# Layer-normalised causal attention plus top-one-routed expert feed-forward, with residual

A Trainium2 kernel in Tile, and a series of changes to it. Each change is traced through the code, then its result is given.

The kernel handles 4096 tokens as eight groups of 512, each held in its own `xs[g]` tile, and splits most operands into a high and a low half so that TensorE can work in 16-bit types. `prepare(g)` normalises a group, transposes it by DMA, computes expert affinities and writes a second normalised copy to `x2_d`; `scores`, `attend` and `project` perform causal softmax attention with PSUM accumulation. `route()` assigns every token a slot in 39 tiles of 128 rows, eight of them fixed to one expert each and 31 whose expert is read at run time from `esi`. The expert steps are a software pipeline of `gather`, `turn`, `weigh`, `layer1`, `layer2` and `scatter`, interleaved in the code with the attention steps, and `collect` finally adds the scattered rows to `xs[g]`. Semaphores and slot releases come from the tracked reads and writes of each tile.

## The reference

~~~python
import numpy as np
import jax
import jax.numpy as jnp
def _softmax(x, axis=-1):
    return jax.nn.softmax(x, axis=axis)
def _gelu(x):
    return jax.nn.gelu(x, approximate=True)
def _silu(x):
    return jax.nn.silu(x)
def _sigmoid(x):
    return jax.nn.sigmoid(x)
def _layernorm(x, axis=-1, eps=1e-05):
    m = jnp.mean(x, axis=axis, keepdims=True)
    v = jnp.var(x, axis=axis, keepdims=True)
    return (x - m) / jnp.sqrt(v + eps)
def _scatter_add(tgt, idx, src, axis=0):
    return tgt.at[idx].add(src)
def _segment_sum(src, seg, n):
    return jax.ops.segment_sum(src, seg, n)
kernel_name = 'mk_prb_d1_jaxref_r8_dc11f1'
def setup_inputs(seed: int=0):
    np.random.seed(seed)
    _w = jnp.asarray
    def _L0_attn_setup():
        import jax, jax.numpy as jnp
        import numpy as np
        D_MODEL = 128
        SCALE = float(np.sqrt(D_MODEL))
        key = jax.random.key(seed)
        k1, k2, k3 = jax.random.split(key, 3)
        input_data = jax.random.normal(k1, (4, 256, D_MODEL), dtype=jnp.float32)
        qk = jax.random.normal(k2, (D_MODEL, D_MODEL), dtype=jnp.float32) / SCALE
        ov = jax.random.normal(k3, (D_MODEL, D_MODEL), dtype=jnp.float32) / SCALE
        return {'input_data': input_data, 'qk': qk, 'ov': ov}
    _L0_attn_in = _L0_attn_setup()
    def _L0_ffn_setup():
        import jax, jax.numpy as jnp
        import numpy as np
        B, S, D, F, E = (8, 128, 128, 512, 8)
        EPS = 1e-05
        key = jax.random.key(seed)
        ks = jax.random.split(key, 4)
        s = 0.02
        return {'input_features': jax.random.normal(ks[0], (B, S, D), jnp.float32), 'centroids': jax.random.normal(ks[1], (E, D), jnp.float32) * 0.1, 'ln_g': jnp.ones((E, D), jnp.float32), 'ln_b': jnp.zeros((E, D), jnp.float32), 'w1': jax.random.normal(ks[2], (E, D, F), jnp.float32) * s, 'b1': jnp.zeros((E, F), jnp.float32), 'w2': jax.random.normal(ks[3], (E, F, D), jnp.float32) * s, 'b2': jnp.zeros((E, D), jnp.float32)}
    _L0_ffn_in = _L0_ffn_setup()
    _d = {'L0_attn_input_data': _L0_attn_in['input_data'], 'L0_attn_qk': _L0_attn_in['qk'], 'L0_attn_ov': _L0_attn_in['ov'], 'L0_ffn_centroids': _L0_ffn_in['centroids'], 'L0_ffn_ln_g': _L0_ffn_in['ln_g'], 'L0_ffn_ln_b': _L0_ffn_in['ln_b'], 'L0_ffn_w1': _L0_ffn_in['w1'], 'L0_ffn_b1': _L0_ffn_in['b1'], 'L0_ffn_w2': _L0_ffn_in['w2'], 'L0_ffn_b2': _L0_ffn_in['b2']}
    _x0 = _d['L0_attn_input_data']
    _d['L0_attn_input_data'] = jax.random.normal(jax.random.fold_in(jax.random.key(seed), 1), (2, 2048, 128), dtype=_x0.dtype)
    del _x0
    return _d
def reference(L0_attn_input_data, L0_attn_qk, L0_attn_ov, L0_ffn_centroids, L0_ffn_ln_g, L0_ffn_ln_b, L0_ffn_w1, L0_ffn_b1, L0_ffn_w2, L0_ffn_b2):
    def _L0_attn_ref(input_data, qk, ov):
        import jax, jax.numpy as jnp
        import numpy as np
        D_MODEL = 128
        SCALE = float(np.sqrt(D_MODEL))
        S = input_data.shape[1]
        scores = jnp.einsum('bsd,de,bte->bst', input_data, qk, input_data) / SCALE
        causal = jnp.tril(jnp.ones((S, S), dtype=bool))
        scores = jnp.where(causal, scores, -jnp.inf)
        attn = jax.nn.softmax(scores, axis=-1)
        return jnp.einsum('bst,btd,de->bse', attn, input_data, ov)
    def _L0_ffn_ref(input_features, centroids, ln_g, ln_b, w1, b1, w2, b2):
        import jax, jax.numpy as jnp
        import numpy as np
        B, S, D, F, E = (8, 128, 128, 512, 8)
        EPS = 1e-05
        x = input_features.reshape(-1, D)
        aff = jax.lax.stop_gradient(x @ centroids.T)
        eid = jnp.argmax(aff, axis=-1)
        alpha = jax.nn.sigmoid(jnp.sum(x * centroids[eid], axis=-1, keepdims=True))
        mu = jnp.mean(x, axis=-1, keepdims=True)
        var = jnp.mean((x - mu) ** 2, axis=-1, keepdims=True)
        xn = (x - mu) * jax.lax.rsqrt(var + EPS)
        xln = xn * ln_g[eid] + ln_b[eid]
        onehot = jax.nn.one_hot(eid, E, dtype=x.dtype)
        ffn = jnp.zeros_like(x)
        for e in range(E):
            h = jax.nn.relu(xln @ w1[e] + b1[e])
            ffn = ffn + onehot[:, e:e + 1] * (h @ w2[e] + b2[e])
        out = x + alpha * ffn
        return out.reshape(input_features.shape)
    x = L0_attn_input_data
    xn = _layernorm(x, axis=-1)
    x = x + _L0_attn_ref(xn, L0_attn_qk, L0_attn_ov) + _L0_ffn_ref(xn, L0_ffn_centroids, L0_ffn_ln_g, L0_ffn_ln_b, L0_ffn_w1, L0_ffn_b1, L0_ffn_w2, L0_ffn_b2)
    return x
_drawn_inputs = setup_inputs
def setup_inputs(seed=0):
    import zlib
    import numpy as np
    out = dict(_drawn_inputs(seed))
    spreads = {'L0_ffn_ln_g': (1.0, 0.6),
     'L0_ffn_ln_b': (0.0, 2.0),
     'L0_ffn_b1': (0.0, 0.635),
     'L0_ffn_b2': (0.0, 0.1)}
    factors = {}
    for name, (base, spread) in spreads.items():
        noise = np.random.default_rng([zlib.crc32(name.encode()), seed]).standard_normal(out[name].shape)
        drawn = base * np.exp(spread * noise) if base else spread * noise
        out[name] = jnp.asarray(drawn.astype(out[name].dtype))
    for name, factor in factors.items():
        out[name] = (out[name] * factor).astype(out[name].dtype)
    return out
~~~

## The kernel

This version passes the check below.

~~~python
from contextlib import ExitStack
import concourse.bass as bass
import concourse.tile as tile
from concourse import mybir
from concourse.masks import make_causal_mask, make_identity
from concourse._compat import with_exitstack
F32 = mybir.dt.float32
F16 = mybir.dt.float16
BF16 = mybir.dt.bfloat16
I32 = mybir.dt.int32
AF = mybir.ActivationFunctionType
ALU = mybir.AluOpType
AX = mybir.AxisListType
EPS = 1e-5
EXPONENT = 0x7F800000
@with_exitstack
def kernel_body(
    ctx: ExitStack,
    tc: tile.TileContext,
    x: bass.AP,
    qk: bass.AP,
    ov: bass.AP,
    centroids: bass.AP,
    ln_g: bass.AP,
    ln_b: bass.AP,
    w1: bass.AP,
    b1: bass.AP,
    w2: bass.AP,
    b2: bass.AP,
    out: bass.AP,
):
    nc = tc.nc
    B, S, D = x.shape
    E, _, F = w1.shape
    P = 128
    GT = 4
    G = GT * P
    NG = B * S // G
    GB = S // G
    NT = B * S // P
    NTOK = B * S
    NFC = F // P
    NDYN = NT - 1
    NTILE = E + NDYN
    W = 4 * F
    assert D == P and S % G == 0 and F == 512 and S <= 2048 and E == 8 and NT == 32
    XS = 1.0
    X2S = 1.0
    PS = 1.0
    const = ctx.enter_context(tc.tile_pool(name="const", bufs=1))
    whole = ctx.enter_context(tc.tile_pool(name="whole", bufs=NG))
    two = ctx.enter_context(tc.tile_pool(name="two", bufs=2))
    big = ctx.enter_context(tc.tile_pool(name="big", bufs=5))
    small = ctx.enter_context(tc.tile_pool(name="small", bufs=4))
    ps_mm = ctx.enter_context(tc.tile_pool(name="ps_mm", bufs=3, space=bass.MemoryType.PSUM))
    ps_sc = ctx.enter_context(tc.tile_pool(name="ps_sc", bufs=2, space=bass.MemoryType.PSUM))
    ps_o = ctx.enter_context(tc.tile_pool(name="ps_o", bufs=1, space=bass.MemoryType.PSUM))
    x2_d = nc.dram_tensor("x2_rows", (NTOK, 2 * D), F16, kind="Internal").ap()
    y_d = nc.dram_tensor("y_rows", (NTOK, D), F32, kind="Internal").ap()
    x_t = x.rearrange("b (g j p) d -> (b g) p j d", j=GT, p=P)
    out_t = out.rearrange("b (g j p) d -> (b g) p j d", j=GT, p=P)
    x2_t = x2_d.rearrange("(g j p) d -> g p j d", j=GT, p=P)
    y_t = y_d.rearrange("(g j p) d -> g p j d", j=GT, p=P)
    def flat(t):
        return t.rearrange("p a b -> p (a b)")
    def C(name, shape, dtype=F32):
        return const.tile(shape, dtype, tag=name, name=name)
    xs = [whole.tile([P, GT, D], F32, tag="x", name=f"x_{g}") for g in range(NG)]
    qk_sb = C("qk_sb", [P, D])
    cen = C("cen", [E, D])
    lnr = C("lnr", [E, 2, D])
    b1_sb = C("b1_sb", [E, F])
    b2_sb = C("b2_sb", [E, D])
    ov_sb = C("ov_sb", [P, D])
    nc.sync.dma_start(out=xs[0], in_=x_t[0])
    nc.scalar.dma_start(out=qk_sb, in_=qk)
    nc.scalar.dma_start(out=cen, in_=centroids)
    nc.sync.dma_start(out=xs[1], in_=x_t[1])
    nc.scalar.dma_start(out=lnr[:, 0, :], in_=ln_g)
    nc.scalar.dma_start(out=lnr[:, 1, :], in_=ln_b)
    nc.scalar.dma_start(out=b1_sb, in_=b1)
    nc.scalar.dma_start(out=b2_sb, in_=b2)
    nc.scalar.dma_start(out=ov_sb, in_=ov)
    raw = []
    for k in range(E // 2):
        t = big.tile([P, 8, G], F16, tag="pT", name=f"raw_{k}")
        raw.append(t.rearrange("p a b -> p (a b)").bitcast(F32).rearrange("p (e h f) -> p e h f", e=2, h=2))
    nc.sync.dma_start(out=xs[2], in_=x_t[2])
    for e in range(E):
        r = raw[e // 2][:, e % 2]
        nc.sync.dma_start(out=r[:, 0, :], in_=w1[e])
        nc.sync.dma_start(
            out=r[:, 1, :].rearrange("p (c d) -> p c d", c=NFC),
            in_=w2[e].rearrange("(c p) d -> p c d", p=P),
        )
        if e % 2 == 1 and 3 + e // 2 < NG:
            nc.sync.dma_start(out=xs[3 + e // 2], in_=x_t[3 + e // 2])
    nc.sync.dma_start(out=xs[7], in_=x_t[7])
    ident = C("ident", [P, P])
    make_identity(nc, ident)
    onesf = C("onesf", [P, P])
    nc.gpsimd.memset(onesf, 1.0)
    minus_half = C("minus_half", [P, 2 * E])
    nc.gpsimd.memset(minus_half, -0.5)
    cmask = two.tile([P, P], F32, tag="tmpc", name="cmask")
    make_causal_mask(nc, cmask, mask_val=-1.0e30)
    identb = C("identb", [P, P], BF16)
    nc.scalar.copy(identb, ident)
    cmaskb = C("cmaskb", [P, P], BF16)
    nc.scalar.copy(cmaskb, cmask)
    onesb = C("onesb", [P, P], BF16)
    nc.gpsimd.memset(onesb, 1.0)
    def iota(name, shape, pattern, base=0, mult=0, dtype=F32):
        t = C(name, shape, dtype)
        nc.gpsimd.iota(
            t, pattern, base=base, channel_multiplier=mult, allow_small_or_imprecise_dtypes=True
        )
        return t
    tri = C("tri", [P, P], BF16)
    nc.gpsimd.affine_select(
        tri, onesb, pattern=[[1, P]], compare_op=ALU.is_gt, fill=0.0, base=0, channel_multiplier=-1
    )
    before = C("before", [NT, NT, E], BF16)
    nc.gpsimd.affine_select(
        before,
        onesb[0:NT, 0:1].unsqueeze(2).to_broadcast([NT, NT, E]),
        pattern=[[1, NT], [0, E]],
        compare_op=ALU.is_gt,
        fill=0.0,
        base=0,
        channel_multiplier=-1,
    )
    rev = iota("rev", [P, NT, E], [[0, NT], [-1, E]], base=E)
    cols = iota("cols", [P, P], [[1, P]], dtype=F16)
    tilenum = iota("tilenum", [P, NTILE], [[1, NTILE]], dtype=F16)
    tok = C("tok", [P, NT], F16)
    for h, (lo, base) in enumerate(((0, -NTOK // 2), (NT // 2, 1))):
        nc.gpsimd.iota(
            tok[:, lo : lo + NT // 2],
            [[P, NT // 2]],
            base=base,
            channel_multiplier=1,
            allow_small_or_imprecise_dtypes=True,
        )
    eP = iota("eP", [P, E], [[P, E]])
    ePrev = iota("ePrev", [P, E], [[-P, E]], base=(E - 1) * P)
    dynnum = iota("dynnum", [P, NDYN], [[1, NDYN]])
    lower = C("lower", [P, E, E])
    nc.gpsimd.affine_select(
        lower,
        onesf[:, 0 : E * E].rearrange("p (a b) -> p a b", a=E),
        pattern=[[1, E], [-1, E]],
        compare_op=ALU.is_gt,
        fill=0.0,
        base=0,
        channel_multiplier=0,
    )
    rowi = iota("rowi", [96, 1], [[0, 1]], mult=1, dtype=I32)
    nc.vector.tensor_scalar(rowi, rowi, 31, None, ALU.bitwise_and)
    rowf = C("rowf", [96, 1])
    nc.vector.tensor_copy(rowf, rowi)
    def mm(name, shape=None, dtype=F32):
        return ps_mm.tile(shape or [P, G], dtype, tag="mm", name=name)
    def pow2(dst, squares, n, factor, name):
        t = small.tile([P, n], F32, tag="pw", name=f"pw_{name}")
        nc.gpsimd.tensor_tensor(t, squares, minus_half[:, 0:n], ALU.pow)
        nc.vector.tensor_scalar(t.bitcast(I32), t.bitcast(I32), EXPONENT, None, ALU.bitwise_and)
        nc.vector.tensor_scalar(dst, t, factor, None, ALU.mult)
    tr = mm("ps_tr0")
    nc.tensor.transpose(tr[:, 0:E], cen, ident[:E, :E])
    cT = C("cT", [P, E])
    nc.vector.tensor_copy(cT, tr[:, 0:E])
    sq = small.tile([P, 2], F32, tag="sq", name="sq")
    junk = flat(two.tile([P, GT, D], F32, tag="xn2", name="junk_qk"))
    nc.scalar.activation(junk[:, 0:D], qk_sb, AF.Square, accum_out=sq[:, 0:1])
    nc.scalar.activation(junk[:, 0:E], cT, AF.Square, accum_out=sq[:, 1:2])
    nrm = mm("ps_nrm0")
    nc.tensor.matmul(nrm[:, 0:2], lhsT=onesf, rhs=sq, start=True, stop=True)
    sqs = small.tile([P, 2], F32, tag="sqs", name="sqs")
    nc.vector.tensor_scalar(sqs, nrm[:, 0:2], 130.0, 1e-30, ALU.mult, ALU.max)
    s_qc = C("s_qc", [P, 2])
    pow2(s_qc, sqs, 2, 1024.0, "qc")
    inv_qc = C("inv_qc", [P, 2])
    nc.vector.reciprocal(inv_qc, s_qc)
    sscale = C("sscale", [P, 1])
    nc.vector.tensor_scalar(
        sscale, inv_qc[:, 0:1], 1.0 / (XS * XS * float(D) ** 0.5), None, ALU.mult
    )
    nascale = C("nascale", [P, 1])
    nc.vector.tensor_scalar(nascale, inv_qc[:, 1:2], -1.0 / XS, None, ALU.mult)
    qks = C("qks", [P, 2, D], F16)
    nc.scalar.activation(qks[:, 0, :], qk_sb, AF.Copy, scale=s_qc[:, 0:1])
    nc.vector.scalar_tensor_tensor(
        qks[:, 1, :], qk_sb, s_qc[:, 0:1], qks[:, 0, :], ALU.mult, ALU.subtract
    )
    cTs = C("cTs", [P, 2, E], F16)
    nc.vector.tensor_scalar(cTs[:, 0, :], cT, s_qc[:, 1:2], None, ALU.mult)
    nc.vector.scalar_tensor_tensor(
        cTs[:, 1, :], cT, s_qc[:, 1:2], cTs[:, 0, :], ALU.mult, ALU.subtract
    )
    ovs = C("ovs", [P, D])
    nc.scalar.mul(ovs, ov_sb, 1.0 / (PS * XS))
    v, xnT, qT = ([None] * NG for _ in range(3))
    aff = C("aff", [P, NT, E])
    def moments(g):
        st = small.tile([P, GT, 6], F32, tag="st", name=f"st_{g}")
        mv = small.tile([P, GT, 2], F32, tag="mv", name=f"mv_{g}")
        for j in range(GT):
            nc.vector.bn_stats(st[:, j, :], xs[g][:, j, :])
        for j in range(GT):
            nc.vector.bn_aggr(mv[:, j, :], st[:, j, :])
        ve = small.tile([P, 2, GT], F32, tag="ve", name=f"ve_{g}")
        var = mv[:, :, 1:2].rearrange("p j o -> p (j o)")
        nc.vector.tensor_scalar(ve[:, 0, :], var, EPS, None, ALU.add)
        nc.vector.tensor_scalar(ve[:, 1, :], var, 1.0 + EPS, EPS * EPS, ALU.mult, ALU.add)
        rstd = small.tile([P, 2, GT], F32, tag="rstd", name=f"rstd_{g}")
        nc.gpsimd.tensor_tensor(flat(rstd), flat(ve), minus_half[:, 0 : 2 * GT], ALU.pow)
        return mv, rstd
    def normalize(g, dst, mv, rstd):
        for j in range(GT):
            nc.vector.tensor_scalar(
                dst[:, j, :],
                xs[g][:, j, :],
                mv[:, j, 0:1],
                rstd[:, j : j + 1],
                ALU.subtract,
                ALU.mult,
            )
    def prepare(g):
        xn = two.tile([P, GT, D], F32, tag="xn", name=f"xn_{g}")
        mv, rstd = moments(g)
        normalize(g, xn, mv, rstd[:, 0, :])
        v[g] = whole.tile([P, 2, GT, D], F16, tag="v", name=f"v_{g}")
        nc.scalar.copy(v[g][:, 0], xn)
        nc.gpsimd.tensor_tensor(v[g][:, 1], xn, v[g][:, 0], ALU.subtract)
        xnT[g] = whole.tile([P, 2, G], F16, tag="xnT", name=f"xnT_{g}")
        nc.sync.dma_start(
            out=xnT[g].rearrange("p h (j q) -> p (h j) q", j=GT),
            in_=v[g].rearrange("p h j d -> p (h j d)"),
            transpose=True,
        )
        pa = mm(f"ps_a_{g}", [P, GT, 2, E])
        for j in range(GT):
            nc.tensor.matmul(
                flat(pa[:, j]),
                lhsT=xnT[g][:, 0, j * P : (j + 1) * P],
                rhs=flat(cTs),
                start=True,
                stop=False,
            )
            nc.tensor.matmul(
                pa[:, j, 0, :],
                lhsT=xnT[g][:, 1, j * P : (j + 1) * P],
                rhs=cTs[:, 0, :],
                start=False,
                stop=True,
            )
        af = aff[:, g * GT : (g + 1) * GT, :]
        nc.vector.tensor_copy(af, pa[:, :, 0, :])
        nc.vector.tensor_tensor(af, af, pa[:, :, 1, :], ALU.add)
        xn2 = two.tile([P, GT, D], F32, tag="xn2", name=f"xn2_{g}")
        normalize(g, xn2, mv, rstd[:, 1, :])
        x2 = two.tile([P, GT, 2, D], F16, tag="x2", name=f"x2_{g}")
        nc.scalar.copy(x2[:, :, 0, :], xn2)
        nc.gpsimd.tensor_tensor(x2[:, :, 1, :], xn2, x2[:, :, 0, :], ALU.subtract)
        nc.sync.dma_start(out=x2_t[g], in_=x2.rearrange("p j h d -> p j (h d)"))
        nc.gpsimd.tensor_tensor(xs[g], xs[g], xn, ALU.add)
    def queries(g):
        pq = mm(f"ps_q_{g}")
        for i, (a, b) in enumerate(((0, 0), (0, 1), (1, 0))):
            nc.tensor.matmul(
                pq, lhsT=qks[:, a, :], rhs=xnT[g][:, b, :], start=i == 0, stop=i == 2
            )
        qT[g] = two.tile([P, 2, G], F16, tag="qT", name=f"qT_{g}")
        nc.scalar.copy(qT[g][:, 0, :], pq)
        nc.vector.tensor_tensor(qT[g][:, 1, :], pq, qT[g][:, 0, :], ALU.subtract)
    wres = C("wres", [P, E, W], F16)
    brow = C("brow", [96, F + D], BF16)
    inv_y = C("inv_y", [P, E])
    def weights():
        tr = mm("ps_tr1")
        nc.tensor.transpose(tr[:, 0:E], lnr[:, 0, :], ident[:E, :E])
        nc.tensor.transpose(tr[:, E : 2 * E], lnr[:, 1, :], ident[:E, :E])
        lnT = C("lnT", [P, 2, E])
        nc.vector.tensor_copy(lnT, tr[:, 0 : 2 * E].rearrange("p (a e) -> p a e", a=2))
        ssq = C("ssq", [P, 5, E])
        nc.vector.memset(ssq[:, 4, :], 0.0)
        for e in range(E):
            for h in range(2):
                junk = flat(two.tile([P, GT, D], F32, tag="xn2", name=f"junk_{e}_{h}"))
                nc.scalar.activation(
                    junk,
                    raw[e // 2][:, e % 2, h, :],
                    AF.Square,
                    accum_out=ssq[:, 2 * h, e : e + 1],
                )
        g2 = small.tile([P, E], F32, tag="g2", name="g2")
        nc.vector.tensor_tensor(g2, lnT[:, 0, :], lnT[:, 0, :], ALU.mult)
        nc.vector.tensor_tensor(ssq[:, 1, :], ssq[:, 0, :], g2, ALU.mult)
        nc.vector.tensor_tensor(ssq[:, 3, :], lnT[:, 1, :], lnT[:, 1, :], ALU.mult)
        b1q = small.tile([E, 1], F32, tag="b1q", name="b1q")
        junk = flat(two.tile([P, GT, D], F32, tag="xn2", name="junk_b1"))
        nc.scalar.activation(junk[0:E, :], b1_sb, AF.Square, accum_out=b1q)
        nc.vector.tensor_scalar(ssq[0:E, 4, :], ident[0:E, 0:E], b1q, None, ALU.mult)
        nrm = mm("ps_nrm1", [P, 5, E])
        nc.tensor.matmul(
            flat(nrm), lhsT=onesf, rhs=flat(ssq), start=True, stop=True
        )
        nr = small.tile([P, 5, E], F32, tag="nr", name="nr")
        nc.vector.tensor_copy(nr, nrm)
        bh = small.tile([P, 2, E], F32, tag="bh", name="bh")
        nc.vector.tensor_tensor(bh[:, 0, :], nr[:, 0, :], nr[:, 3, :], ALU.mult)
        nc.vector.scalar_tensor_tensor(
            bh[:, 0, :], nr[:, 1, :], 130.0, bh[:, 0, :], ALU.mult, ALU.add
        )
        nc.vector.tensor_tensor(bh[:, 0, :], bh[:, 0, :], nr[:, 4, :], ALU.add)
        nc.vector.tensor_scalar(bh[:, 0, :], bh[:, 0, :], 3.0, 1e-30, ALU.mult, ALU.max)
        nc.vector.tensor_scalar(bh[:, 1, :], nr[:, 2, :], 1e-30, None, ALU.max)
        sw = C("sw", [P, 2, E])
        pow2(flat(sw), flat(bh), 2 * E, 16384.0, "w")
        s1 = C("s1", [P, E])
        nc.vector.tensor_scalar(s1, sw[:, 0, :], 1.0 / X2S, None, ALU.mult)
        sy = C("sy", [P, E])
        nc.vector.tensor_tensor(sy, sw[:, 0, :], sw[:, 1, :], ALU.mult)
        nc.vector.reciprocal(inv_y, sy)
        gs = C("gs", [P, E])
        nc.vector.tensor_tensor(gs, lnT[:, 0, :], s1, ALU.mult)
        scol = C("scol", [E, 2])
        dia = small.tile([E, 2, E], F32, tag="dia", name="dia")
        nc.vector.tensor_tensor(dia[:, 0, :], ident[0:E, 0:E], sw[0:E, 0, :], ALU.mult)
        nc.vector.tensor_tensor(dia[:, 1, :], ident[0:E, 0:E], sy[0:E, :], ALU.mult)
        nc.vector.tensor_reduce(scol, dia, AX.X, ALU.add)
        bm = C("bm", [P, E, E])
        nc.vector.memset(bm, 0.0)
        nc.vector.tensor_copy(flat(bm)[:, 0 : E * E : E + 1], lnT[:, 1, :])
        pb = mm("ps_b1")
        for e in range(E):
            nc.tensor.matmul(
                pb[0:E, :],
                lhsT=bm[:, e, :],
                rhs=raw[e // 2][:, e % 2, 0, :],
                start=e == 0,
                stop=e == E - 1,
            )
        rows = C("rows", [E, F + D])
        nc.vector.tensor_tensor(rows[:, 0:F], pb[0:E, :], b1_sb, ALU.add)
        nc.vector.tensor_scalar(rows[:, 0:F], rows[:, 0:F], scol[:, 0:1], None, ALU.mult)
        nc.vector.tensor_scalar(rows[:, F : F + D], b2_sb, scol[:, 1:2], None, ALU.mult)
        nc.gpsimd.memset(brow, 0.0)
        for k in range(3):
            part = brow[32 * k : 32 * k + E, :]
            nc.vector.tensor_copy(part, rows)
            if k < 2:
                nc.vector.tensor_tensor(rows, rows, part, ALU.subtract)
        for e in range(E):
            r = raw[e // 2][:, e % 2]
            for h, sc in ((0, gs[:, e : e + 1]), (1, sw[:, 1, e : e + 1])):
                hi = wres[:, e, 2 * h * F : (2 * h + 1) * F]
                lo = wres[:, e, (2 * h + 1) * F : (2 * h + 2) * F]
                nc.scalar.activation(hi, r[:, h, :], AF.Copy, scale=sc)
                nc.vector.scalar_tensor_tensor(lo, r[:, h, :], sc, hi, ALU.mult, ALU.subtract)
    ids, sids = C("ids", [P, NTILE], I32), C("sids", [P, NTILE], I32)
    esi = C("esi", [P, NDYN], I32)
    sel = C("sel", [96, NTILE], BF16)
    alpha = C("alpha", [P, NT])
    def R(name, shape, dtype=F32):
        return const.tile(shape, dtype, tag=name, name=name)
    def route():
        mx = R("mx", [P, NT])
        nc.vector.tensor_reduce(mx, aff, AX.X, ALU.max)
        cand = R("cand", [P, NT, E])
        bc = lambda t: t.unsqueeze(2).to_broadcast([P, NT, E])
        nc.vector.tensor_tensor(cand, aff, bc(mx), ALU.is_equal)
        nc.vector.tensor_tensor(cand, cand, rev, ALU.mult)
        mc = R("mc", [P, NT])
        nc.vector.tensor_reduce(mc, cand, AX.X, ALU.max)
        oh = R("oh", [P, NT, E])
        nc.vector.tensor_tensor(oh, cand, bc(mc), ALU.is_equal)
        ohb = R("ohb", [P, NT, E], BF16)
        nc.vector.tensor_copy(ohb, oh)
        pc = mm("ps_cnt")
        for e in range(E):
            nc.tensor.matmul(
                pc[0:NT, e : e + 1], lhsT=ohb[:, :, e], rhs=onesb[:, 0:1], start=True, stop=True
            )
        cnt = R("cnt", [NT, E], BF16)
        nc.vector.tensor_copy(cnt, pc[0:NT, 0:E])
        cb = R("cb", [NT, NT, E], BF16)
        nc.vector.tensor_tensor(
            cb, before, cnt.unsqueeze(1).to_broadcast([NT, NT, E]), ALU.mult
        )
        pr = mm("ps_rank")
        nc.tensor.matmul(pr[:, 0 : NT * E], lhsT=tri, rhs=flat(ohb), start=True, stop=False)
        nc.tensor.matmul(
            pr[:, 0 : NT * E], lhsT=onesb[0:NT, :], rhs=flat(cb), start=False, stop=True
        )
        nc.tensor.matmul(
            pr[:, NT * E : NT * E + E], lhsT=onesb[0:NT, :], rhs=cnt, start=True, stop=True
        )
        ti = R("ti", [P, E], I32)
        nc.vector.tensor_scalar(
            ti, pr[:, NT * E : NT * E + E], -1.0, 0.0, ALU.add, ALU.max
        )
        nc.vector.tensor_scalar(ti, ti, 7, None, ALU.arith_shift_right)
        tv = R("tv", [P, E])
        nc.vector.tensor_copy(tv, ti)
        lo3 = R("lo3", [P, E, E])
        nc.vector.tensor_tensor(lo3, lower, tv.unsqueeze(1).to_broadcast([P, E, E]), ALU.mult)
        base = R("base", [P, E])
        nc.vector.tensor_reduce(base, lo3, AX.X, ALU.add)
        de = R("de", [P, E])
        nc.vector.scalar_tensor_tensor(de, base, float(P), ePrev, ALU.mult, ALU.add)
        rank = pr[:, 0 : NT * E].rearrange("p (t e) -> p t e", e=E)
        sl = R("sl", [P, NT, E])
        nc.vector.scalar_tensor_tensor(
            sl, rank, float(P), de.unsqueeze(1).to_broadcast([P, NT, E]), ALU.is_ge, ALU.mult
        )
        nc.vector.tensor_tensor(sl, sl, rank, ALU.add)
        nc.vector.tensor_tensor(
            sl, sl, eP.unsqueeze(1).to_broadcast([P, NT, E]), ALU.add
        )
        nc.vector.tensor_tensor(sl, sl, oh, ALU.mult)
        slot = R("slot", [P, NT])
        nc.vector.tensor_reduce(slot, sl, AX.X, ALU.add)
        sli = R("sli", [P, 3, NT], I32)
        nc.vector.tensor_copy(sli[:, 0, :], slot)
        nc.vector.tensor_scalar(sli[:, 1, :], sli[:, 0, :], P - 1, None, ALU.bitwise_and)
        nc.vector.tensor_scalar(sli[:, 2, :], sli[:, 0, :], 7, None, ALU.arith_shift_right)
        slb = R("slb", [P, 2, NT], F16)
        nc.vector.tensor_copy(slb, sli[:, 1:3, :])
        eqt = big.tile([P, NT, NTILE], F16, tag="p", name="eqt", bufs=3)
        val = big.tile([P, NT, NTILE], F16, tag="p", name="val", bufs=3)
        nc.vector.tensor_tensor(
            eqt,
            slb[:, 1, :].unsqueeze(2).to_broadcast([P, NT, NTILE]),
            tilenum.unsqueeze(1).to_broadcast([P, NT, NTILE]),
            ALU.is_equal,
        )
        nc.gpsimd.tensor_tensor(
            val, eqt, tok.unsqueeze(2).to_broadcast([P, NT, NTILE]), ALU.mult
        )
        eqr = big.tile([P, NT, P], F16, tag="pT", name="eqr")
        for k in range(4):
            ks = slice(8 * k, 8 * k + 8)
            nc.vector.tensor_tensor(
                eqr[:, ks, :],
                slb[:, 0, ks].unsqueeze(2).to_broadcast([P, 8, P]),
                cols.unsqueeze(1).to_broadcast([P, 8, P]),
                ALU.is_equal,
            )
        pi = mm("ps_ids")[:, 0:NTILE]
        for t in range(NT):
            nc.tensor.matmul(
                pi, lhsT=eqr[:, t, :], rhs=val[:, t, :], start=t == 0, stop=t == NT - 1
            )
        idf = R("idf", [P, 2, NTILE])
        nc.vector.tensor_scalar(idf[:, 0, :], pi, 0.0, -1.0, ALU.is_gt, ALU.mult)
        nc.vector.scalar_tensor_tensor(
            idf[:, 0, :], pi, float(NTOK // 2), idf[:, 0, :], ALU.add, ALU.add
        )
        nc.vector.tensor_copy(ids, idf[:, 0, :])
        nc.vector.tensor_scalar(idf[:, 1, :], pi, 0.0, 4.0 * NTOK, ALU.is_equal, ALU.mult)
        nc.vector.tensor_tensor(sids, idf[:, 0, :], idf[:, 1, :], ALU.add)
        inc = R("inc", [P, E])
        nc.vector.tensor_tensor(inc, base, tv, ALU.add)
        ge = R("ge", [P, NDYN, E])
        nc.vector.tensor_tensor(
            ge,
            dynnum.unsqueeze(2).to_broadcast([P, NDYN, E]),
            inc.unsqueeze(1).to_broadcast([P, NDYN, E]),
            ALU.is_ge,
        )
        esf = R("esf", [P, NTILE])
        nc.vector.tensor_copy(esf[:, 0:E], tilenum[:, 0:E])
        nc.vector.tensor_reduce(esf[:, E:NTILE], ge, AX.X, ALU.add)
        nc.vector.tensor_scalar(
            esf[:, E:NTILE], esf[:, E:NTILE], float(E - 1), None, ALU.min
        )
        nc.vector.tensor_copy(esi, esf[:, E:NTILE])
        nc.vector.tensor_scalar(sel, esf[0:96, :], rowf, None, ALU.is_equal)
        ex = R("ex", [P, NT])
        nc.scalar.activation(ex, mx, AF.Exp, scale=nascale)
        nc.vector.tensor_scalar(ex, ex, 1.0, None, ALU.add)
        nc.vector.reciprocal(ex, ex)
        nc.vector.tensor_tensor(
            cand, oh, inv_y.unsqueeze(1).to_broadcast([P, NT, E]), ALU.mult
        )
        nc.vector.tensor_reduce(alpha, cand, AX.X, ALU.add)
        nc.vector.tensor_tensor(alpha, alpha, ex, ALU.mult)
    xg, xT, wt, hid, yt = ({} for _ in range(5))
    def gather(u):
        xg[u] = small.tile([P, 2 * D], F16, tag="xg", name=f"xg_{u}", bufs=6)
        nc.gpsimd.indirect_dma_start(
            out=xg[u],
            out_offset=None,
            in_=x2_d,
            in_offset=bass.IndirectOffsetOnAxis(ap=ids[:, u : u + 1], axis=0),
        )
    def turn(u):
        xT[u] = small.tile([P, 2, P], F16, tag="xT", name=f"xT_{u}")
        nc.sync.dma_start(out=xT[u], in_=xg[u], transpose=True)
    def weigh(u):
        if u < E:
            wt[u] = wres[:, u, :]
        else:
            e = nc.values_load(
                esi[0:1, u - E : u - E + 1],
                engines=[mybir.EngineType.SP],
                min_val=0,
                max_val=E - 1,
                skip_runtime_bounds_check_because="made on the chip, below 8",
            )
            wt[u] = small.tile([P, W], F16, tag="wt", name=f"wt_{u}", bufs=3)
            nc.sync.dma_start(
                out=wt[u], in_=wres[:, bass.ds(e, 1), :].rearrange("p a b -> p (a b)")
            )
    def layer1(u):
        ph = mm(f"ps_h_{u}")
        w = wt[u]
        row = sel[:, u : u + 1].to_broadcast([96, P])
        for c in range(NFC):
            o = ph[:, c * P : (c + 1) * P]
            hi = w[:, c * P : (c + 1) * P]
            lo = w[:, F + c * P : F + (c + 1) * P]
            nc.tensor.matmul(o, lhsT=hi, rhs=xT[u][:, 0, :], start=True, stop=False)
            nc.tensor.matmul(o, lhsT=hi, rhs=xT[u][:, 1, :], start=False, stop=False)
            nc.tensor.matmul(o, lhsT=lo, rhs=xT[u][:, 0, :], start=False, stop=False)
            nc.tensor.matmul(
                o, lhsT=brow[:, c * P : (c + 1) * P], rhs=row, start=False, stop=True
            )
        hid[u] = two.tile([P, GT, 2, D], F16, tag="x2", name=f"hid_{u}").rearrange("p j h d -> p (j h d)").rearrange("p (a f) -> p a f", a=2)
        nc.scalar.activation(hid[u][:, 0, :], ph, AF.Relu)
        nc.vector.scalar_tensor_tensor(
            hid[u][:, 1, :], ph, 0.0, hid[u][:, 0, :], ALU.max, ALU.subtract
        )
    def layer2(u):
        py = mm(f"ps_y_{u}")
        w = wt[u]
        o = py[:, 0:D]
        for c in range(NFC):
            hi = hid[u][:, 0, c * P : (c + 1) * P]
            lo = hid[u][:, 1, c * P : (c + 1) * P]
            whi = w[:, 2 * F + c * D : 2 * F + (c + 1) * D]
            wlo = w[:, 3 * F + c * D : 3 * F + (c + 1) * D]
            nc.tensor.matmul(o, lhsT=hi, rhs=whi, start=c == 0, stop=False)
            nc.tensor.matmul(o, lhsT=hi, rhs=wlo, start=False, stop=False)
            nc.tensor.matmul(o, lhsT=lo, rhs=whi, start=False, stop=False)
        nc.tensor.matmul(
            o,
            lhsT=sel[:, u : u + 1].to_broadcast([96, P]),
            rhs=brow[:, F : F + D],
            start=False,
            stop=True,
        )
        yt[u] = small.tile([P, D], F32, tag="y", name=f"y_{u}")
        nc.scalar.copy(yt[u], o)
    def scatter(u):
        k = nc.gpsimd.indirect_dma_start(
            out=y_d,
            out_offset=bass.IndirectOffsetOnAxis(ap=sids[:, u : u + 1], axis=0),
            in_=yt[u],
            in_offset=None,
            bounds_check=NTOK - 1,
            oob_is_err=False,
        )
        ins = getattr(k, "ins", k)
        if u:
            tc.declare_no_dep(ins, group="scatter", reason="a token has one slot")
        tc.add_to_no_dep_group("scatter", ins)
    def collect(g):
        ys = two.tile([P, GT, D], F32, tag="xn", name=f"ys_{g}")
        nc.sync.dma_start(out=ys, in_=y_t[g])
        for j in range(GT):
            t = g * GT + j
            nc.vector.scalar_tensor_tensor(
                xs[g][:, j, :], ys[:, j, :], alpha[:, t : t + 1], xs[g][:, j, :], ALU.mult, ALU.add
            )
    pT, rden = {}, {}
    load = {"a": 0.0, "v": 0.0, "g": 0.0}
    def scores(g, j):
        b0 = g // GB * GB
        nch = g - b0 + 1
        n = (g - b0) * G + (j + 1) * P
        nh = (nch + 1) // 2
        if j == 0:
            for c in range(nch):
                pT[g, c] = big.tile([P, 8, G], F16, tag="pT", name=f"pT_{g}_{c}")
            rden[g] = small.tile([P, GT], F32, tag="rden", name=f"rden_{g}")
        nm = small.tile([P, 4], F32, tag="nm", name=f"nm_{g}_{j}")
        halves = []
        for h in range(nh):
            m = min(2 * G, n - h * 2 * G)
            sc = ps_sc.tile([P, 2 * G], F32, tag="sc", name=f"ps_s_{g}_{j}_{h}")
            for k in range((m + G - 1) // G):
                wd = min(G, m - k * G)
                c = 2 * h + k
                o = sc[:, k * G : k * G + wd]
                diag = c == nch - 1
                for i, (a, b) in enumerate(((0, 0), (0, 1), (1, 0))):
                    nc.tensor.matmul(
                        o,
                        lhsT=qT[g][:, a, j * P : (j + 1) * P],
                        rhs=xnT[b0 + c][:, b, 0:wd],
                        start=i == 0,
                        stop=i == 2 and not diag,
                    )
                if diag:
                    nc.tensor.matmul(
                        sc[:, m - P : m], lhsT=identb, rhs=cmaskb, start=False, stop=True
                    )
            nc.vector.tensor_reduce(nm[:, h : h + 1], sc[:, 0:m], AX.X, ALU.max, negate=True)
            halves.append((sc, m))
            load["v"] += 0.1 + m / 960
            load["a"] += 0.4 + m / 1200
        if nh == 2:
            nc.vector.tensor_scalar(
                nm[:, 2:3], nm[:, 0:1], nm[:, 1:2], sscale[:, 0:1], ALU.min, ALU.mult
            )
        else:
            nc.vector.tensor_scalar(nm[:, 2:3], nm[:, 0:1], sscale[:, 0:1], None, ALU.mult)
        rs = small.tile([P, 2], F32, tag="rs", name=f"rs_{g}_{j}")
        for h, (sc, m) in enumerate(halves):
            p = big.tile([P, 2 * G], F32, tag="p", name=f"p_{g}_{j}_{h}", bufs=3)
            nc.scalar.activation(
                p[:, 0:m],
                sc[:, 0:m],
                AF.Exp,
                bias=nm[:, 2:3],
                scale=sscale[:, 0:1],
                accum_out=rs[:, h : h + 1],
            )
            for k in range((m + G - 1) // G):
                wd = min(G, m - k * G)
                c = 2 * h + k
                p16 = small.tile([P, 2 * G], F16, tag="p16", name=f"p16_{g}_{j}_{c}")
                src = p[:, k * G : k * G + wd]
                hi, lo = p16[:, 0:wd], p16[:, wd : 2 * wd]
                if load["a"] + 0.52 <= load["v"] + 0.34:
                    nc.scalar.copy(hi, src)
                    load["a"] += 0.12 + 0.4 * wd / G
                else:
                    nc.vector.tensor_copy(hi, src)
                    load["v"] += 0.08 + 0.26 * wd / G
                if load["g"] + 1.1 <= load["v"] + 0.6:
                    nc.gpsimd.tensor_tensor(lo, src, hi, ALU.subtract)
                    load["g"] += 0.08 + 1.03 * wd / G
                else:
                    nc.vector.tensor_tensor(lo, src, hi, ALU.subtract)
                    load["v"] += 0.08 + 0.52 * wd / G
                nb = wd // P
                if nb == GT:
                    nc.sync.dma_start(
                        out=pT[g, c][:, :, j * P : (j + 1) * P], in_=p16, transpose=True
                    )
                else:
                    for h2, part in ((0, hi), (1, lo)):
                        nc.sync.dma_start(
                            out=pT[g, c][:, h2 * GT : h2 * GT + nb, j * P : (j + 1) * P],
                            in_=part,
                            transpose=True,
                        )
        if nh == 2:
            nc.vector.tensor_tensor(rs[:, 0:1], rs[:, 0:1], rs[:, 1:2], ALU.add)
        nc.vector.reciprocal(rden[g][:, j : j + 1], rs[:, 0:1])
    acc = {}
    def attend(g, c):
        b0 = g // GB * GB
        nch = g - b0 + 1
        if c == 0:
            acc[g] = ps_o.tile([P, G], F32, tag="o", name=f"ps_o_{g}")
        o = acc[g]
        for i in range(GT):
            q0 = i * P if c == nch - 1 else 0
            for k, (a, b) in enumerate(((0, 0), (0, 1), (1, 0))):
                nc.tensor.matmul(
                    o[:, q0:G],
                    lhsT=v[b0 + c][:, a, i, :],
                    rhs=pT[g, c][:, b * GT + i, q0:G],
                    start=c == 0 and i == 0 and k == 0,
                    stop=c == nch - 1 and i == GT - 1 and k == 2,
                )
    def project(g):
        oT = flat(two.tile([P, GT, D], F32, tag="xn2", name=f"oT_{g}"))
        nc.scalar.copy(oT, acc[g])
        pz = mm(f"ps_z_{g}", [P, GT, D])
        for j in range(GT):
            nc.tensor.matmul(
                pz[:, j, :], lhsT=oT[:, j * P : (j + 1) * P], rhs=ovs, start=True, stop=True
            )
        for j in range(GT):
            nc.vector.scalar_tensor_tensor(
                xs[g][:, j, :], pz[:, j, :], rden[g][:, j : j + 1], xs[g][:, j, :], ALU.mult, ALU.add
            )
    def store(g):
        nc.sync.dma_start(out=out_t[g], in_=xs[g])
    order = list(range(GB)) + list(range(NG - 1, GB - 1, -1))
    steps = []
    prev = None
    for g in order + [None]:
        late = []
        if prev is not None:
            nch = prev % GB + 1
            late = [(1.3, lambda p=prev, c=c: attend(p, c)) for c in range(nch)]
            late.append((0.9, lambda p=prev: project(p)))
        if g is not None:
            cost = 0.65 * (g % GB + 0.6)
            for j in range(GT):
                steps.append((g, cost, lambda g=g, j=j: scores(g, j)))
                take = (len(late) + GT - 1 - j) // (GT - j)
                for cst, f in late[:take]:
                    steps.append((g, 2 * cst, f))
                late = late[take:]
        else:
            for cst, f in late:
                steps.append((None, 2 * cst, f))
        prev = g
    experts = []
    AHEAD = (5, 3, 2)
    for u in range(NTILE + 2):
        def step(u=u):
            for f, lag in (
                (gather, AHEAD[0]),
                (turn, AHEAD[1]),
                (weigh, AHEAD[2]),
                (layer1, 0),
                (layer2, -1),
                (scatter, -2),
            ):
                for k in range(u + lag + 1) if u == 0 else (u + lag,):
                    if 0 <= k < NTILE:
                        f(k)
        experts.append(step)
    prepare(0)
    queries(0)
    prepare(1)
    weights()
    ready = {0}
    done_prep = 2
    routed = False
    at = 0
    total = sum(c for _, c, _ in steps)
    start_at = None
    spent = 0.0
    LAST = 0.85
    for g, cost, f in steps:
        if g is not None and g not in ready:
            queries(g)
            ready.add(g)
        f()
        spent += cost
        if done_prep < NG:
            prepare(done_prep)
            done_prep += 1
        elif not routed:
            route()
            routed = True
            start_at = spent
        else:
            want = len(experts) * (spent - start_at) / (LAST * total - start_at)
            while at < len(experts) and at < want:
                experts[at]()
                at += 1
    for e in experts[at:]:
        e()
    for g in order:
        collect(g)
        store(g)
_INS = [
    "L0_attn_input_data",
    "L0_attn_qk",
    "L0_attn_ov",
    "L0_ffn_centroids",
    "L0_ffn_ln_g",
    "L0_ffn_ln_b",
    "L0_ffn_w1",
    "L0_ffn_b1",
    "L0_ffn_w2",
    "L0_ffn_b2",
]
_OUTS = [((2, 2048, 128), "float32")]
def kernel(**inputs):
    import numpy as _np
    import concourse.bacc as _bacc
    import concourse.tile as _tile
    from concourse import mybir as _mybir
    from concourse.bass_utils import run_bass_kernel_spmd as _run
    nc = _bacc.Bacc("TRN2", target_bir_lowering=False, num_devices=1)
    arrays, args = {}, []
    for name in _INS:
        a = _np.ascontiguousarray(inputs[name])
        arrays[f"in_{name}_dram"] = a
        args.append(nc.dram_tensor(f"in_{name}_dram", a.shape, _mybir.dt.from_np(a.dtype), kind="ExternalInput").ap())
    for i, (shape, dtype) in enumerate(_OUTS):
        dt = _mybir.dt.from_np(_np.dtype(dtype))
        args.append(nc.dram_tensor(f"out_{i}_dram", shape, dt, kind="ExternalOutput").ap())
    with _tile.TileContext(nc) as tc:
        kernel_body(tc, *args)
    r = _run(nc, [arrays], core_ids=[0])
    got = tuple(r.results[0][f"out_{i}_dram"] for i in range(len(_OUTS)))
    return got[0]
~~~

## The check

Each version is built for the chip and then run in the instruction-level simulator with its race detector on. The run must end, and the outputs must be finite and agree with the reference within bounds. A version can fail by a data race (a PSUM bank conflict among them), a semaphore race, a deadlock, NaN or inf, wrong values, a read of memory that it has not written, or a refusal by the build. The simulator fills memory that was never written with NaN and refuses most reads of bytes that still belong to an earlier tile. Tile gives a tile its slot at its first write; tiles of one tag take their slots in the order in which the code first writes them, while other ready work may be reordered; a deadlock over slots is found when the kernel is built.

## Change 1, to the kernel above

~~~diff
--- before.py
+++ after.py
@@ -358,7 +358,7 @@
                 hi = wres[:, e, 2 * h * F : (2 * h + 1) * F]
                 lo = wres[:, e, (2 * h + 1) * F : (2 * h + 2) * F]
                 nc.scalar.activation(hi, r[:, h, :], AF.Copy, scale=sc)
-                nc.vector.scalar_tensor_tensor(lo, r[:, h, :], sc, hi, ALU.mult, ALU.subtract)
+                nc.gpsimd.scalar_tensor_tensor(lo, r[:, h, :], sc, hi, ALU.mult, ALU.subtract)
     ids, sids = C("ids", [P, NTILE], I32), C("sids", [P, NTILE], I32)
     esi = C("esi", [P, NDYN], I32)
     sel = C("sel", [96, NTILE], BF16)
@@ -426,10 +426,11 @@
         nc.vector.tensor_copy(sli[:, 0, :], slot)
         nc.vector.tensor_scalar(sli[:, 1, :], sli[:, 0, :], P - 1, None, ALU.bitwise_and)
         nc.vector.tensor_scalar(sli[:, 2, :], sli[:, 0, :], 7, None, ALU.arith_shift_right)
-        slb = R("slb", [P, 2, NT], F16)
+        slb = R("slb", [P, 2, NT], BF16)
         nc.vector.tensor_copy(slb, sli[:, 1:3, :])
-        eqt = big.tile([P, NT, NTILE], F16, tag="p", name="eqt", bufs=3)
-        val = big.tile([P, NT, NTILE], F16, tag="p", name="val", bufs=3)
+        eqt = big.tile([P, NT, NTILE], BF16, tag="p", name="eqt", bufs=3)
+        val = big.tile([P, NT, NTILE], BF16, tag="p", name="val1", bufs=3)
+        val2 = big.tile([P, NT, NTILE], BF16, tag="p", name="val2", bufs=3)
         nc.vector.tensor_tensor(
             eqt,
             slb[:, 1, :].unsqueeze(2).to_broadcast([P, NT, NTILE]),
~~~

The change moves the low-half weight computation in `weights()` to GpSimd, turns `slb`, `eqt` and `val` into BF16, and declares one more tile, `val2`. Two things are to be checked: whether GpSimd accepts `scalar_tensor_tensor` with these operands and the per-partition scalar `sc`, and whether BF16 `val` holds every token number from `tok` exactly.

In `weights()` the loop over `e` and `h` makes 16 passes. Each writes `hi` with `nc.scalar.activation` and then `lo` with `nc.gpsimd.scalar_tensor_tensor(lo, r[:, h, :], sc, hi, ALU.mult, ALU.subtract)`. All operands lie in SBUF, which GpSimd can reach, and `sc` is a `[P, 1]` column. Reach is not enough: this fused instruction, two tensors with a scalar between two operations, belongs to the Vector engine alone. The build refuses the line on its first pass, `e = 0`, `h = 0`.

`tok` holds -2048 to -1 in its first 16 columns and 1 to 2048 in the rest. F16 has 11 significant bits and holds each of these integers; BF16 has 8, so 257 already cannot be held. `val` would carry rounded token numbers into `pi`, `ids` and `sids`, and some rows of `y_d` would never be scattered. `val2` is never written and takes no slot.

The call `weights()` stands before the loop over `steps` that reaches `route()`, so the refused instruction is met before the rounding.

Verdict: the build refuses it.

Result: the version was refused by the build.

~~~text
ValueError: I-410: Engine Pool is invalid for TensorScalarPtr instruction. Must be DVE. A scalar_tensor_tensor runs only on the Vector engine (DVE), and the compiler refuses the program. Use nc.vector.scalar_tensor_tensor
  line 798, in kernel: kernel_body(tc, *args)
  line 737, in kernel_body: weights()
  line 361, in weights: nc.gpsimd.scalar_tensor_tensor(lo, r[:, h, :], sc, hi, ALU.mult, ALU.subtract)
~~~

## Change 2, to the kernel above

~~~diff
--- before.py
+++ after.py
@@ -75,7 +75,8 @@
     nc.sync.dma_start(out=xs[0], in_=x_t[0])
     nc.scalar.dma_start(out=qk_sb, in_=qk)
     nc.scalar.dma_start(out=cen, in_=centroids)
-    nc.sync.dma_start(out=xs[1], in_=x_t[1])
+    for g in range(1, NG):
+        nc.sync.dma_start(out=xs[g], in_=x_t[g])
     nc.scalar.dma_start(out=lnr[:, 0, :], in_=ln_g)
     nc.scalar.dma_start(out=lnr[:, 1, :], in_=ln_b)
     nc.scalar.dma_start(out=b1_sb, in_=b1)
@@ -85,7 +86,6 @@
     for k in range(E // 2):
         t = big.tile([P, 8, G], F16, tag="pT", name=f"raw_{k}")
         raw.append(t.rearrange("p a b -> p (a b)").bitcast(F32).rearrange("p (e h f) -> p e h f", e=2, h=2))
-    nc.sync.dma_start(out=xs[2], in_=x_t[2])
     for e in range(E):
         r = raw[e // 2][:, e % 2]
         nc.sync.dma_start(out=r[:, 0, :], in_=w1[e])
~~~

The change issues the loads of `xs[1]` to `xs[7]` together at the start and removes the separate load of `xs[2]`, leaving the loads inside and after the weight loop. Two things are to be checked: whether each tile loaded twice receives both writes in order and before any reader or update of it, and whether the `x` tag has a slot for every tile at once.

The new loop loads `xs[1]` to `xs[7]`. The weight loop loads `xs[3]` to `xs[6]` again at `e` = 1, 3, 5 and 7, and the line after it loads `xs[7]` again, so five tiles receive the same bytes of `x_t[g]` twice. Both loads go out on the sync queue. In the Trainium skill, "DMA: Bandwidth & Descriptors" states that only a completion semaphore orders two transfers. The second load is a tracked write after a write, so it waits for the first one's completion.

The first readers `bn_stats` and `normalize`, and the first update `nc.gpsimd.tensor_tensor(xs[g], xs[g], xn, ALU.add)`, all stand in `prepare(g)`, which is called after every load in the code. They depend on the last load, so no load can overwrite an updated tile.

The pool `whole` has `bufs=NG`, which is 8, and the tag `x` names exactly `xs[0]` to `xs[7]`. A repeated load writes a tile that already holds its slot, so no load waits for a release.

Verdict: it passes the check.

Result: the version passed the check.

## Change 3, to the kernel above

~~~diff
--- before.py
+++ after.py
@@ -511,7 +511,7 @@
                 skip_runtime_bounds_check_because="made on the chip, below 8",
             )
             wt[u] = small.tile([P, W], F16, tag="wt", name=f"wt_{u}", bufs=3)
-            nc.sync.dma_start(
+            nc.scalar.dma_start(
                 out=wt[u], in_=wres[:, bass.ds(e, 1), :].rearrange("p a b -> p (a b)")
             )
     def layer1(u):
@@ -576,6 +576,7 @@
                 xs[g][:, j, :], ys[:, j, :], alpha[:, t : t + 1], xs[g][:, j, :], ALU.mult, ALU.add
             )
     pT, rden = {}, {}
+    routed = [False]
     load = {"a": 0.0, "v": 0.0, "g": 0.0}
     def scores(g, j):
         b0 = g // GB * GB
@@ -641,7 +642,7 @@
                 else:
                     nc.vector.tensor_copy(hi, src)
                     load["v"] += 0.08 + 0.26 * wd / G
-                if load["g"] + 1.1 <= load["v"] + 0.6:
+                if not routed[0] and load["g"] + 1.1 <= load["v"] + 0.6:
                     nc.gpsimd.tensor_tensor(lo, src, hi, ALU.subtract)
                     load["g"] += 0.08 + 1.03 * wd / G
                 else:
@@ -715,7 +716,7 @@
                 steps.append((None, 2 * cst, f))
         prev = g
     experts = []
-    AHEAD = (5, 3, 2)
+    AHEAD = (5, 3, 1)
     for u in range(NTILE + 2):
         def step(u=u):
             for f, lag in (
@@ -736,7 +737,6 @@
     weights()
     ready = {0}
     done_prep = 2
-    routed = False
     at = 0
     total = sum(c for _, c, _ in steps)
     start_at = None
@@ -751,9 +751,9 @@
         if done_prep < NG:
             prepare(done_prep)
             done_prep += 1
-        elif not routed:
+        elif not routed[0]:
             route()
-            routed = True
+            routed[0] = True
             start_at = spent
         else:
             want = len(experts) * (spent - start_at) / (LAST * total - start_at)
~~~

The change issues the dynamic weight copy from the scalar queue, shortens the `weigh` lead to one, and stops giving GpSimd the `lo` subtraction after routing. Two things are to be checked: whether every `wt[u]` is requested before `layer1(u)` reads it, and whether the register behind `e` is loaded on the engine that issues the copy using it.

With a lead of 1, step 0 calls `weigh(0)` and `weigh(1)`, and each later step `u` calls `weigh(u + 1)` before `layer1(u)`. From `u = 1` on, `wt[u]` is therefore requested one step before its first reader, and `wt[0]` earlier in the same step. Its second reader, `layer2(u)`, runs in step `u + 1`, so `weigh(u + 1)` needs the slot of `wt[u - 2]`, last read in step `u - 1`. The three buffers suffice, and the first place holds.

For `u < E` the weights are the static slice `wres[:, u, :]`. From `u = 8` on, `nc.values_load` runs with `engines=[mybir.EngineType.SP]`, so `e` lives in a register of SP. The copy is now `nc.scalar.dma_start`, issued by Activation, and its source `wres[:, bass.ds(e, 1), :]` takes its offset from `e`. The Trainium skill, in "Trainium Architecture — The Big Picture", gives every engine its own instruction stream and sequencer.

Activation's sequencer would have to form the address from a register it does not own. The build refuses this copy at `weigh(8)`, called in step 7.

Verdict: the build refuses it.

Result: the version was refused by the build.

~~~text
AssertionError: Invalid engine Activation for AP AP(tensor=Tile(name='wres_206', shape=VecI64([128, 8, 2048]), dtype=dt.float16, base_partition=0, manual_sbuf_range=None, manual_base_name=None, donated_from=None), offset=RuntimeValue(val=BinaryOp(left=RuntimeValue(val=RegisterHandles(handles=(RegisterHandle(name="SP_tmp_load_esi_211_1512", engine=SP),)), min_val=0, max_val=7, guaranteed_mod_val=0, out_of_modulus=1), right=RuntimeValue(val=2048, min_val=2048, max_val=2048, guaranteed_mod_val=0, out_of_modulus=2048), op=mult), min_val=0, max_val=14336, guaranteed_mod_val=0, out_of_modulus=2048), ap=[[16384, 128], [1, 2048]], const_val=None, runtime_checks=(), dep_tracking_offset=None)
  line 797, in kernel: kernel_body(tc, *args)
[cut]
~~~

## Change 4, to the kernel above

~~~diff
--- before.py
+++ after.py
@@ -505,13 +505,13 @@
         else:
             e = nc.values_load(
                 esi[0:1, u - E : u - E + 1],
-                engines=[mybir.EngineType.SP],
+                engines=[mybir.EngineType.Activation],
                 min_val=0,
                 max_val=E - 1,
                 skip_runtime_bounds_check_because="made on the chip, below 8",
             )
             wt[u] = small.tile([P, W], F16, tag="wt", name=f"wt_{u}", bufs=3)
-            nc.sync.dma_start(
+            nc.scalar.dma_start(
                 out=wt[u], in_=wres[:, bass.ds(e, 1), :].rearrange("p a b -> p (a b)")
             )
     def layer1(u):
@@ -576,6 +576,7 @@
                 xs[g][:, j, :], ys[:, j, :], alpha[:, t : t + 1], xs[g][:, j, :], ALU.mult, ALU.add
             )
     pT, rden = {}, {}
+    routed = [False]
     load = {"a": 0.0, "v": 0.0, "g": 0.0}
     def scores(g, j):
         b0 = g // GB * GB
@@ -641,7 +642,7 @@
                 else:
                     nc.vector.tensor_copy(hi, src)
                     load["v"] += 0.08 + 0.26 * wd / G
-                if load["g"] + 1.1 <= load["v"] + 0.6:
+                if not routed[0] and load["g"] + 1.1 <= load["v"] + 0.6:
                     nc.gpsimd.tensor_tensor(lo, src, hi, ALU.subtract)
                     load["g"] += 0.08 + 1.03 * wd / G
                 else:
@@ -715,7 +716,7 @@
                 steps.append((None, 2 * cst, f))
         prev = g
     experts = []
-    AHEAD = (5, 3, 2)
+    AHEAD = (5, 3, 1)
     for u in range(NTILE + 2):
         def step(u=u):
             for f, lag in (
@@ -736,7 +737,6 @@
     weights()
     ready = {0}
     done_prep = 2
-    routed = False
     at = 0
     total = sum(c for _, c, _ in steps)
     start_at = None
@@ -751,9 +751,9 @@
         if done_prep < NG:
             prepare(done_prep)
             done_prep += 1
-        elif not routed:
+        elif not routed[0]:
             route()
-            routed = True
+            routed[0] = True
             start_at = spent
         else:
             want = len(experts) * (spent - start_at) / (LAST * total - start_at)
~~~

The change moves both the load of `e` and the dynamic weight copy to the Activation engine, shortens the `weigh` lead to one, and keeps the `lo` subtraction off GpSimd after routing. Two things are to be checked: whether the engine named in `values_load` is the one issuing the copy, and whether `wt`, with three buffers, is filled before `layer1` without a circular wait.

`nc.values_load` now names `mybir.EngineType.Activation`, and the copy that uses `e` in `bass.ds(e, 1)` is `nc.scalar.dma_start`, which Activation issues. The register and the instruction that forms its address from it belong to one engine. Its inputs are ordered too: `esi` is written in `route()` and `wres` in `weights()`, both before any expert step.

With a lead of 1, step `u` calls `weigh(u + 1)`, then `layer1(u)`, then `layer2(u - 1)`. The dynamic tiles start at 8, so `wt[8]`, `wt[9]` and `wt[10]` take the three slots in steps 7, 8 and 9. `wt[11]`, in step 10, needs `wt[8]` released; its readers are `layer1(8)` in step 8 and `layer2(8)` in step 9. The Activation work those readers need, the Relu into `hid[8]` and the earlier reads that free their PSUM slots, is laid out by step 9, ahead of the waiting copy. No circle closes.

In `scores`, `routed[0]` is read while the code is laid out and chooses which engine writes `lo`; VectorE computes the same subtraction.

Verdict: it passes the check.

Result: the version passed the check.

## Change 5, to the kernel above

~~~diff
--- before.py
+++ after.py
@@ -505,7 +505,7 @@
         else:
             e = nc.values_load(
                 esi[0:1, u - E : u - E + 1],
-                engines=[mybir.EngineType.SP],
+                engines=[mybir.EngineType.Activation],
                 min_val=0,
                 max_val=E - 1,
                 skip_runtime_bounds_check_because="made on the chip, below 8",
@@ -576,6 +576,7 @@
                 xs[g][:, j, :], ys[:, j, :], alpha[:, t : t + 1], xs[g][:, j, :], ALU.mult, ALU.add
             )
     pT, rden = {}, {}
+    routed = [False]
     load = {"a": 0.0, "v": 0.0, "g": 0.0}
     def scores(g, j):
         b0 = g // GB * GB
@@ -715,7 +716,7 @@
                 steps.append((None, 2 * cst, f))
         prev = g
     experts = []
-    AHEAD = (5, 3, 2)
+    AHEAD = (5, 3, 1)
     for u in range(NTILE + 2):
         def step(u=u):
             for f, lag in (
~~~

The change loads `e` on the Activation engine, binds `routed` to a list ahead of `scores`, and shortens the `weigh` lead to one. Two things are to be checked: whether `routed` is false when `elif not routed` first tests it, so that `route()` runs once, and whether the queue issuing the `wt` copy can read the register holding `e`.

`routed = [False]` is bound ahead of `scores`, but the line `routed = False` after `done_prep = 2` is still there, and both assign the same local name of `kernel_body`. The loop over `steps` therefore starts with plain `False`. Six steps take `prepare(2)` to `prepare(7)`; the seventh finds `not routed` true, calls `route()` and sets `routed = True`. `scores` never reads the name, so routing happens once and the first place holds.

The tuple `AHEAD = (5, 3, 1)` makes step `u` call `weigh(u + 1)` ahead of `layer1(u)`, so the shorter lead still requests each tile before its reader. Tiles 0 to 7 use the static slice `wres[:, u, :]` and need no register.

For tile 8, in step 7, `nc.values_load` places `e` in a register of Activation. The copy that follows is still `nc.sync.dma_start`, issued by SP, with the source `wres[:, bass.ds(e, 1), :]`. SP's sequencer must compute that address and holds no such register, so the build refuses the copy there.

Verdict: the build refuses it.

Result: the version was refused by the build.

~~~text
AssertionError: Invalid engine SP for AP AP(tensor=Tile(name='wres_206', shape=VecI64([128, 8, 2048]), dtype=dt.float16, base_partition=0, manual_sbuf_range=None, manual_base_name=None, donated_from=None), offset=RuntimeValue(val=BinaryOp(left=RuntimeValue(val=RegisterHandles(handles=(RegisterHandle(name="Activation_tmp_load_esi_211_1512", engine=Activation),)), min_val=0, max_val=7, guaranteed_mod_val=0, out_of_modulus=1), right=RuntimeValue(val=2048, min_val=2048, max_val=2048, guaranteed_mod_val=0, out_of_modulus=2048), op=mult), min_val=0, max_val=14336, guaranteed_mod_val=0, out_of_modulus=2048), ap=[[16384, 128], [1, 2048]], const_val=None, runtime_checks=(), dep_tracking_offset=None)
  line 798, in kernel: kernel_body(tc, *args)
[cut]
~~~

## Change 6, to the kernel above

~~~diff
--- before.py
+++ after.py
@@ -357,8 +357,13 @@
             for h, sc in ((0, gs[:, e : e + 1]), (1, sw[:, 1, e : e + 1])):
                 hi = wres[:, e, 2 * h * F : (2 * h + 1) * F]
                 lo = wres[:, e, (2 * h + 1) * F : (2 * h + 2) * F]
-                nc.scalar.activation(hi, r[:, h, :], AF.Copy, scale=sc)
-                nc.vector.scalar_tensor_tensor(lo, r[:, h, :], sc, hi, ALU.mult, ALU.subtract)
+                if h == 0:
+                    nc.scalar.activation(hi, r[:, h, :], AF.Copy, scale=sc)
+                    nc.vector.scalar_tensor_tensor(lo, r[:, h, :], sc, hi, ALU.mult, ALU.subtract)
+                else:
+                    nc.scalar.activation(r[:, h, :], r[:, h, :], AF.Copy, scale=sc)
+                    nc.scalar.copy(hi, r[:, h, :])
+                    nc.gpsimd.tensor_tensor(lo, r[:, h, :], hi, ALU.subtract)
     ids, sids = C("ids", [P, NTILE], I32), C("sids", [P, NTILE], I32)
     esi = C("esi", [P, NDYN], I32)
     sel = C("sel", [96, NTILE], BF16)
@@ -505,13 +510,13 @@
         else:
             e = nc.values_load(
                 esi[0:1, u - E : u - E + 1],
-                engines=[mybir.EngineType.SP],
+                engines=[mybir.EngineType.Activation],
                 min_val=0,
                 max_val=E - 1,
                 skip_runtime_bounds_check_because="made on the chip, below 8",
             )
             wt[u] = small.tile([P, W], F16, tag="wt", name=f"wt_{u}", bufs=3)
-            nc.sync.dma_start(
+            nc.scalar.dma_start(
                 out=wt[u], in_=wres[:, bass.ds(e, 1), :].rearrange("p a b -> p (a b)")
             )
     def layer1(u):
~~~

The change scales the second-layer weights in place before splitting them, with GpSimd taking the subtraction, and moves the load of `e` and the dynamic weight copy to Activation. Two things are to be checked: whether every reader needing unscaled `r[:, 1, :]` precedes the in-place write, and whether `e` sits in a register of the engine that issues the `wt` copy.

`r[:, 1, :]` is the second-layer weight of one expert. Its one unscaled reader is the `AF.Square` activation that fills `ssq[:, 2, e]`; the bias matmuls into `pb` read only half 0. The in-place write uses `scale=sc` from `sw[:, 1, e : e + 1]`, and `sw` is computed from the matmul over all of `ssq`. Every Square therefore finishes before any scaling, by data as well as by tile tracking. `pow2` makes `sw` a power of two, so `hi` and `lo` split the same scaled weight. The GpSimd subtraction reads F32 and F16 in SBUF, and the tracked write of `hi` precedes it.

`nc.values_load` names Activation, and `nc.scalar.dma_start` is issued by Activation, so `e` is in the issuer's own register.

With a lead of 2, `wt[11]` is requested in step 9 and needs `wt[8]` released by `layer2(8)`, later in that step. What `layer2(8)` needs from Activation, the Relu into `hid[8]` and the earlier reads that free a PSUM slot of tag `mm`, is laid out before step 9, ahead of the waiting copy, so no circle forms.

Verdict: it passes the check.

Result: the version passed the check.
